# A change to a kernel

A Trainium2 kernel in raw Bass. Each change is traced through the code before it is run; then its result is given, and at the end why.

## The inputs

From the reference program:

~~~python
kernel_name = 'mk_flamingo_gated_d2_seqx_r4_6bc519'
~~~

The reference program's inputs, by name, type and shape:

~~~text
x: float32 [8, 512, 256]
ctx_1024: float32 [8, 512, 256]
fside_BxSx4_0: float32 [8, 512, 4]
g_xattn: float32 [2]
g_ffn: float32 [2]
L0_xattn_Wq: float32 [1024, 256]
L0_xattn_bq: float32 [1024]
L0_xattn_Wk: float32 [1024, 256]
L0_xattn_bk: float32 [1024]
L0_xattn_Wv: float32 [1024, 256]
L0_xattn_bv: float32 [1024]
L0_xattn_Wo: float32 [256, 1024]
L0_xattn_bo: float32 [256]
L0_xattn_Wg: float32 [16, 16]
L0_xattn_bg: float32 [16]
L0_ffn_in_proj_w: float32 [768, 256]
L0_ffn_in_proj_b: float32 [768]
L0_ffn_out_proj_w: float32 [256, 256]
L0_ffn_out_proj_b: float32 [256]
L0_ffn_ln1_g: float32 [256]
L0_ffn_ln1_b: float32 [256]
L0_ffn_ln2_g: float32 [256]
L0_ffn_ln2_b: float32 [256]
L0_ffn_wg: float32 [256, 8]
L0_ffn_w1: float32 [8, 256, 1024]
L0_ffn_b1: float32 [8, 1024]
L0_ffn_w2: float32 [8, 1024, 256]
L0_ffn_b2: float32 [8, 256]
L1_xattn_WQ: float32 [256, 256]
L1_xattn_bQ: float32 [256]
L1_xattn_WK: float32 [256, 256]
L1_xattn_bK: float32 [256]
L1_xattn_WV: float32 [256, 256]
L1_xattn_bV: float32 [256]
L1_xattn_Wl: float32 [256, 2048]
L1_xattn_bl: float32 [256]
L1_ffn_W_fc: float32 [1024, 256]
L1_ffn_W_proj: float32 [256, 1024]
~~~

## The kernel

This version passes the check below. Parts that the changes do not touch are left out, as marked.

~~~python
import math
from contextlib import ExitStack, contextmanager
import numpy as np
import concourse.bass as bass
from concourse import mybir
F32 = mybir.dt.float32
F16 = mybir.dt.float16
ALU = mybir.AluOpType
ACT = mybir.ActivationFunctionType
AXIS_X = mybir.AxisListType.X
P = 128
B, S, D = 8, 512, 256
C = D // P
T = B * S
H0, DK = 16, 64
PAIRS = H0 // 2
HG = H0 // 4
QB = S // P
NT = S // 32
KT = S // P
HM, DM = 4, 64
E, FF = 8, 1024
CAP = T // E
WAVE = 1000.0
TURN = 6.283185
ROUND = 12582912.0
WSCALE = 64.0
CLIP = 1e-6
EPS = 1e-5
MASKED = -1e30
SEP = 9
class Mark:
    def __init__(self, sem, value, order=0):
        self.sem, self.value, self.order = sem, value, order
def latest(marks):
    by_sem = {}
    for m in marks:
        if m is not None and (m.sem not in by_sem or by_sem[m.sem].order < m.order):
            by_sem[m.sem] = m
    return by_sem.values()
class Counter:
    def __init__(self, nc, name, table, prime=0):
        self.name, self.sem, self.table = name, nc.alloc_semaphore(name), table
        self.base, self.k, self.frames = prime, 0, []
        self.total = 0
    def enter(self, loop, i):
        per = self.table["per"].get((loop, self.name), 1)
        self.frames.append((loop, self.base, self.k, per, self.total))
        self.base, self.k = (self.base + self.k) + i * per if per else self.base + self.k, 0
    def leave(self, rounds):
        loop, base, k, _, _ = self.frames.pop()
        per = self.table["new_per"][(loop, self.name)] = self.k
        self.base, self.k = base, k + rounds * per
    def mark(self, ins, name=None, step=1):
        ins.then_inc(self.sem, step)
        self.k += step
        self.total += step
        if name is not None:
            self.table["new_names"][(self.name, name)] = self.k
        return Mark(self.sem, self.base + self.k, self.total)
    def now(self):
        return Mark(self.sem, self.base + self.k, self.total)
    def before(self, name):
        per, entered = self.frames[-1][3:]
        k = self.table["names"].get((self.name, name), 1) - per
        return Mark(self.sem, self.base + k, entered + k)
class Engine:
    def __init__(self, nc, name, eng, table, prime):
        self.e = eng
        self.count = Counter(nc, name, table, prime)
        if prime:
            eng.sem_inc(self.count.sem, prime)
    def wait(self, *marks):
        for m in latest(marks):
            self.e.wait_ge(m.sem, m.value)
    def __call__(self, ins_of, *marks, name=None):
        self.wait(*marks)
        return self.count.mark(ins_of(self.e), name)
def build(nc, table, io):
    o = io.__getitem__
    PRIME = 1200
# ... lines 82 to 85 left out
    dmas = {}
    def dma_counter(name):
        if name not in dmas:
            dmas[name] = Counter(nc, "dma_" + name, table)
            assert not loops, name
        return dmas[name]
    loops = []
    @contextmanager
    def loop(name, n):
        with nc.Fori(0, n) as i:
            loops.append(name)
            every = [pe.count, act.count, dve.count, pool.count, *dmas.values()]
            for c in every:
                c.enter(name, i)
            yield i
            for c in every:
                c.leave(n)
            loops.pop()
    def load(name, dst, src, *marks, eng=None):
        q = eng or nc.sync
        for m in latest(marks):
            q.wait_ge(m.sem, m.value)
        return dma_counter(name).mark(q.dma_start(dst, src), step=16)
    for name in ("const", "wx", "x", "xres", "ctx", "x1out", "z", "w1", "w2", "b1", "wb", "x1in", "ctx1", "out"):
        dma_counter(name)
    def barrier():
        nc.all_engine_barrier()
    def sb(ctx, name, shape, dt=F32):
        return ctx.enter_context(nc.sbuf_tensor(name, shape, dt))
    x1_dram = nc.dram_tensor("x1_scratch", (B, C, P, S), F32, kind="Internal").ap()
    with ExitStack() as top:
        bank = [top.enter_context(nc.psum_tensor(f"bank{i}", [P, 512], F32)) for i in range(8)]
        ident = sb(top, "ident", [P, P])
# ... lines 119 to 123 left out
        def col(name, c=0):
            k = COLS.index((name, c))
            return cols[:, k:k + 1]
        load("const", ident[:, :], o("ident"))
        load("const", cols[:, :], o("cols"))
        c_in = load("const", gates[:, :], o("gates").partition_broadcast(P))
# ... lines 130 to 133 left out
        TX0, TX1, TF0, TF1 = (tanh_g[:, i:i + 1] for i in range(4))
        def matmul(out, pairs, *marks, name=None):
            pe.wait(*marks)
            for n, (lhsT, rhs) in enumerate(pairs):
                last = nc.tensor.matmul(out, lhsT, rhs, start=(n == 0), stop=(n == len(pairs) - 1))
            return pe.count.mark(last, name)
        def interleave(*streams):
            left = list(streams)
            while left:
                for pair in list(left):
                    for _ in range(pair[1]):
                        if next(pair[0], left) is left:
                            left.remove(pair)
                            break
        def layernorm(src, dst, sq, std, mean_ps, var_ps, ready, free, scale=None, shift=None,
                      shaped=lambda a: a):
            out = []
            for _ in layernorm_steps(src, dst, sq, std, mean_ps, var_ps, ready, free, scale, shift, shaped, out):
                pass
            return out
        def layernorm_steps(src, dst, sq, std, mean_ps, var_ps, ready, free, scale=None, shift=None,
                            shaped=lambda a: a, out=None):
            m_mean = matmul(mean_ps, [(ones_mean[:, :], src(c)) for c in range(C)], *ready, *free)
            yield
            m_sq = []
            for c in range(C):
                m_c = dve(lambda e: e.tensor_tensor(shaped(dst(c)), src(c), shaped(mean_ps), ALU.subtract), m_mean)
                m_sq.append(act(lambda e: e.activation(sq[:, c, :], dst(c), ACT.Square), m_c))
            yield
            m_var = matmul(var_ps, [(ones_mean[:, :], sq[:, c, :]) for c in range(C)], m_sq[-1])
            m_std = act(lambda e: e.activation(std[:, :], var_ps, ACT.Sqrt, bias=eps_col[:, 0:1]), m_var)
            yield
            m_r = dve(lambda e: e.reciprocal(std[:, :], std[:, :]), m_std)
            for c in range(C):
                m = dve(lambda e: e.tensor_tensor(dst(c), dst(c), std[:, :], ALU.mult), m_r)
                if scale is not None:
                    m = dve(lambda e: e.tensor_scalar(dst(c), dst(c), scale(c), shift(c), ALU.mult, ALU.add), m)
                out.append(m)
            yield
        with ExitStack() as ctx:
# ... lines 174 to 189 left out
            xres = sb(ctx, "xres", [P, C, S])
# ... lines 191 to 242 left out
            def load_next(b):
                load("x", xin[:, :, :], o("xT")[bass.ds(b, 1)].rearrange("o c p s -> p (o c) s"))
                load("x", box[:, :], o("boxT")[bass.ds(b, 1)].rearrange("o k s -> (o k) s"))
                load("ctx", cin[:, :, :], o("ctxT")[bass.ds(b, 1)].rearrange("o c p s -> p (o c) s"))
            def keys(banks):
                for i in range(PAIRS):
                    k = banks[i % 2]
                    m = matmul(bank[k][:, :], [(wk[:, c, i * P:(i + 1) * P], cin[:, c, :]) for c in range(C)],
                               dmas["ctx"].now(), bank_free[k])
                    bank_free[k] = act(lambda e: e.activation(kT[:, i, :], bank[k][:, :], ACT.Identity,
                                                              bias=col("bk", i)), m)
                    yield
            def values_by_key(banks):
                for i in range(2 * KT):
                    kt, n, k = i // 2, i % 2, banks[i % 2]
                    m = matmul(bank[k][:, :], [(cin[:, c, kt * P:(kt + 1) * P], wv[:, c, n * 512:(n + 1) * 512])
                                               for c in range(C)], dmas["ctx"].now(), bank_free[k])
                    bank_free[k] = act(lambda e: e.activation(vv[:, kt, n * 512:(n + 1) * 512], bank[k][:, :],
                                                              ACT.Copy), m)
                    yield
            def queries(banks, heads_read):
                m_xn = []
                yield from layernorm_steps(lambda c: xin[:, c, :], lambda c: xn[:, c, :], lnsq, std,
                                           bank[banks[0]][:, :], bank[banks[1]][:, :], [dmas["x"].now()],
                                           [bank_free[k] for k in banks], out=m_xn)
                for i in range(PAIRS):
                    k = banks[i % 2]
                    m = matmul(bank[k][:, :], [(wq[:, c, i * P:(i + 1) * P], xn[:, c, :]) for c in range(C)],
                               *m_xn, bank_free[k])
                    bank_free[k] = dve(lambda e: e.tensor_scalar(qT[:, i, :], bank[k][:, :], col("bq", i),
                                                                 DK ** -0.5, ALU.add, ALU.mult), m, *heads_read)
                    yield
# ... lines 275 to 286 left out
                def clip(j0):
                    for j in range(j0, j0 + 4):
                        m = act(lambda e: e.activation(feat32[:, j, 0, :], rb, ACT.Abs, bias=cen_b[:, 0, j:j + 1]))
                        m = dve(lambda e: e.tensor_scalar(feat32[:, j, 0, :], feat32[:, j, 0, :],
                                                          cen_b[:, 1, j:j + 1], 1e-3, ALU.mult, ALU.max), m)
                    return m
                def wrap(j0, m):
                    quad = slice(j0, j0 + 4)
                    m = dve(lambda e: e.tensor_scalar(feat32[:, quad, 0, :], feat32[:, quad, 0, :],
                                                      col("pix_freq"), None, ALU.mult), m)
                    m = dve(lambda e: e.tensor_scalar(feat32[:, quad, 1, :], feat32[:, quad, 0, :],
                                                      ROUND, -ROUND, ALU.add, ALU.add), m)
                    return dve(lambda e: e.tensor_tensor(feat32[:, quad, 0, :], feat32[:, quad, 0, :],
                                                         feat32[:, quad, 1, :], ALU.subtract), m)
# ... lines 301 to 375 left out
            def block_diagonals(g, q, *marks):
                s = g % 2
                act.wait(*marks)
                for h in range(2):
                    rows = slice(64 * h, 64 * h + 64)
                    src = qT[rows, 2 * g:2 * g + 2, bass.ds(q * P, P)].rearrange("p a (j i) -> p a j i", i=32)
                    act(lambda e: e.activation(qbd[rows, s, :, :, 32 * h:32 * h + 32], src, ACT.Copy))
                for h in range(4):
                    rows = slice(32 * h, 32 * h + 32)
                    src = sepA[rows, g, bass.ds(q * P, P)].rearrange("p (j i) -> p j i", i=32)
                    m = act(lambda e: e.activation(abd[rows, s, :, 32 * h:32 * h + 32], src, ACT.Copy))
                return m
            def transition(done, b):
                read = []
                last = project_out(done, read) if done is not None else iter(())
                next(last, None)
                interleave((features(b, [4, 5]), 2), (keys([2, 3]), 1), (last, 1), (values_by_key([4, 5]), 1),
                           (queries([6, 7], read), 1))
                block_diagonals(0, 0, dve.count.now())
                if done is not None:
                    m = dmas["x1out"].now()
                    nc.sync.wait_ge(m.sem, m.value)
                barrier()
            def attention_tiles():
                with loop("qblock", QB) as q:
                    NTILE = HG * QB
# ... lines 402 to 406 left out
                    def finish_tile(t):
                        s = t % 2
                        free = m_TR[t - 2] if t >= 2 else pe.count.before(f"tr{t + 14}")
                        m_stt[t] = dve(lambda e: e.scalar_tensor_tensor(
                            pb[:, s, :], Gb[s][:, :], CLIP * WSCALE, eb[:, s, :], ALU.max, ALU.mult,
                            accum_out=small[:, s, 0:1]), m_G[t], m_exp[t], free, name=f"stt{t}")
                        m = dve(lambda e: e.reciprocal(small[:, s, 1:2], small[:, s, 0:1]), m_stt[t])
                        m_P[t] = dve(lambda e: e.tensor_scalar(pb[:, s, :], pb[:, s, :], small[:, s, 1:2], None,
                                                               ALU.mult), m, name=f"P{t}")
# ... lines 416 to 490 left out
            def attention():
                attention_tiles()
                barrier()
            def tiles_of(b, more):
                load("xres", xres[:, :, :], o("xT")[bass.ds(b, 1)].rearrange("o c p s -> p (o c) s"))
                if more:
                    load_next(b + 1)
                attention()
# ... lines 499 to 506 left out
            nc.sync.wait_ge(dmas["x1out"].now().sem, dmas["x1out"].now().value)
            barrier()
        with ExitStack() as outer:
# ... lines 510 to 520 left out
                sq = sb(ctx, "sq", [P, C, 512])
# ... lines 522 to 632 left out
            with ExitStack() as ctx:
# ... lines 634 to 638 left out
                NTT = T // P
# ... lines 640 to 646 left out
                dve(lambda e: e.memset(ones[:, :], 1.0))
                nc.sync.wait_ge(m_w.sem, m_w.value)
                barrier()
                with loop("logits", B) as b:
                    for c in range(C):
                        m = dve(lambda e: e.tensor_copy(ys[:, c, :], y1T[:, c, bass.ds(b * S, S)]),
                                pe.count.before("lg"), name="ys")
                    pe.wait(m, dve.count.before("lgc"))
                    for t in range(KT):
                        for c in range(C):
# ... lines 657 to 663 left out
                def chain(ins_of):
                    return dve(ins_of, dve.count.now())
# ... lines 666 to 675 left out
                m = act(lambda e: e.activation(wrk[:, :, :], wrk[:, :, :], ACT.Exp), m_hot)
                dve.wait(m)
                chain(lambda e: e.tensor_reduce(top1[:, :, 0], wrk[:, :, :], AXIS_X, ALU.add))
                chain(lambda e: e.reciprocal(top1[:, :, 0], top1[:, :, 0]))
                flat = "p t e -> p (t e)"
                m_in = matmul(bank[0][:, 0:NTT * E], [(tri[:, :], hot[:, :, :].rearrange(flat))], m_hot)
                m_tot = matmul(bank[1][:, 0:NTT * E], [(ones[:, :], hot[:, :, :].rearrange(flat))])
                dve.wait(m_tot)
                chain(lambda e: e.memset(pre[0][:, 0:1, :], 0.0))
                chain(lambda e: e.tensor_copy(pre[0][:, 1:NTT, :].rearrange(flat), bank[1][:, 0:(NTT - 1) * E]))
# ... lines 686 to 699 left out
            with ExitStack() as ctx:
                w1q = sb(ctx, "w1q", [P, C, D])
                w1k = sb(ctx, "w1k", [P, C, D])
                w1v = sb(ctx, "w1v", [P, C, D])
                wl8 = sb(ctx, "wl8", [P, 8, C, D])
                wfc = sb(ctx, "wfc", [P, C, FF])
                wpr = sb(ctx, "wpr", [P, FF // P, D])
                esel = sb(ctx, "esel", [E, E, P])
                xb = sb(ctx, "xb", [P, C, S])
                cb = sb(ctx, "cb", [P, C, S])
                cs = sb(ctx, "cs", [P, KT, E])
                cT = sb(ctx, "cT", [E, S])
                ye = sb(ctx, "ye", [P, 2, C, S])
                r = sb(ctx, "r", [P, C, S])
                yn = sb(ctx, "yn", [P, C, S])
                sq = sb(ctx, "sq2", [P, C, S])
                std = sb(ctx, "std2", [P, S])
                q1 = sb(ctx, "q1", [P, C, S])
                k1 = sb(ctx, "k1", [P, C, S])
                v1 = sb(ctx, "v1", [P, KT, D])
                p1 = sb(ctx, "p1", [P, 2, S])
                st1 = sb(ctx, "st1", [P, 2, 4])
                pT1 = sb(ctx, "pT1", [P, KT, S])
                hb = sb(ctx, "hb", [P, FF // P, S])
                tf5 = sb(ctx, "tf5", [P, 1])
                for dst, src in ((w1q, "L1q"), (w1k, "L1k"), (w1v, "L1v"), (wfc, "wfcT"), (wpr, "wprT")):
                    load("wb", dst[:, :, :], o(src).rearrange("(c p) n -> p c n", p=P))
                load("wb", wl8[:, :, :, :], o("wlT").rearrange("(h c p) n -> p h c n", p=P, c=C))
                m_w = load("wb", esel[:, :, :], o("esel"))
                nc.sync.wait_ge(m_w.sem, m_w.value)
                barrier()
                for h in range(1, 8):
                    dve(lambda e: e.tensor_tensor(wl8[:, 0], wl8[:, 0], wl8[:, h], ALU.add), dve.count.now())
                dve(lambda e: e.tensor_scalar(tf5[:, :], TF1, 0.2, None, ALU.mult))
                wls = wl8[:, 0]
                with loop("layer1", B) as b:
                    barrier()
                    x_in = load("x1in", xb[:, :, :], x1_dram[bass.ds(b, 1)].rearrange("o c p s -> p (o c) s"))
                    c_in = load("ctx1", cb[:, :, :], o("ctxT")[bass.ds(b, 1)].rearrange("o c p s -> p (o c) s"))
                    m = dve(lambda e: e.tensor_copy(cs[:, :, :], coef[:, bass.ds(b * KT, KT), :]))
                    pe.wait(m)
                    for t in range(KT):
                        last = nc.tensor.transpose(bank[0][0:E, t * P:(t + 1) * P], cs[:, t, :], ident[:, :])
                    m = pe.count.mark(last)
                    m_cT = act(lambda e: e.activation(cT[:, :], bank[0][0:E, :], ACT.Copy), m)
                    acc = [bank[6], bank[7]]
                    pe.wait(m_cT)
                    for c in range(C):
                        nc.tensor.matmul(acc[c][:, :], b12[:, c * P:(c + 1) * P], cT[:, :], start=True, stop=False)
                    m_w, m_a = {}, {}
                    yv = [y1T[:, c, bass.ds(b * S, S)] for c in range(C)]
                    def weigh(x):
                        k = x % 2
                        m = matmul(bank[k][:, :], [(esel[:, x, :], cT[:, :])], m_w.get(x - 2), m_cT)
                        for c in range(C):
                            m_w[x] = dve(lambda e: e.tensor_tensor(ye[:, k, c, :], yv[c], bank[k][:, :], ALU.mult),
                                         m, m_a.get(x - 2))
                    weigh(0)
                    for x in range(E):
                        if x + 1 < E:
                            weigh(x + 1)
                        pe.wait(m_w[x])
                        for c in range(C):
                            for i in range(C):
                                last = nc.tensor.matmul(acc[c][:, :], w12[:, x, i, c * P:(c + 1) * P],
                                                        ye[:, x % 2, i, :], start=False,
                                                        stop=(x == E - 1 and i == C - 1))
                        m_a[x] = pe.count.mark(last)
                    for c in range(C):
                        m = dve(lambda e: e.tensor_tensor(r[:, c, :], yv[c], acc[c][:, :], ALU.add), m_a[E - 1])
                    m_y = layernorm(lambda c: r[:, c, :], lambda c: yn[:, c, :], sq, std, bank[0][:, :],
                                    bank[1][:, :], [m], [], lambda c: col("ln2_g", c), lambda c: col("ln2_b", c))
                    dve.wait(x_in)
                    for c in range(C):
                        m = dve(lambda e: e.scalar_tensor_tensor(xb[:, c, :], yn[:, c, :], TF0, xb[:, c, :],
                                                                 ALU.mult, ALU.add), m_y[c])
                    free = {}
                    for c in range(C):
                        mk = matmul(bank[2 + c][:, :], [(w1k[:, i, c * P:(c + 1) * P], cb[:, i, :])
                                                        for i in range(C)], c_in)
                        free[2 + c] = act(lambda e: e.activation(k1[:, c, :], bank[2 + c][:, :], ACT.Identity,
                                                                 bias=col("L1bk", c)), mk)
                    for kt in range(KT):
                        k = 4 + kt % 2
                        mv = matmul(bank[k][:, 0:D], [(cb[:, i, kt * P:(kt + 1) * P], w1v[:, i, :])
                                                      for i in range(C)], free.get(k))
                        free[k] = act(lambda e: e.activation(v1[:, kt, :], bank[k][:, 0:D], ACT.Copy), mv)
                    m_n = layernorm(lambda c: xb[:, c, :], lambda c: yn[:, c, :], sq, std, bank[0][:, :],
                                    bank[1][:, :], [m], [])
                    for c in range(C):
                        mq = matmul(bank[2 + c][:, :], [(w1q[:, i, c * P:(c + 1) * P], yn[:, i, :])
                                                        for i in range(C)], *m_n, free[2 + c])
                        m_q = dve(lambda e: e.tensor_scalar(q1[:, c, :], bank[2 + c][:, :], col("L1bq", c),
                                                            D ** -0.5, ALU.add, ALU.mult), mq)
                    m_S, m_e, m_tr, m_ev = {}, {}, {}, {}
                    for t in range(QB):
                        s = t % 2
                        m_S[t] = matmul(bank[s][:, :], [(q1[:, c, t * P:(t + 1) * P], k1[:, c, :])
                                                        for c in range(C)], m_q, m_e.get(t - 2))
                        m = dve(lambda e: e.tensor_reduce(st1[:, s, 0:1], bank[s][:, :], AXIS_X, ALU.max), m_S[t],
                                m_e.get(t - 2))
                        m = dve(lambda e: e.tensor_scalar(st1[:, s, 1:2], st1[:, s, 0:1], -1.0, None, ALU.mult), m)
                        m_e[t] = act(lambda e: e.activation(p1[:, s, :], bank[s][:, :], ACT.Exp,
                                                            bias=st1[:, s, 1:2], accum_out=st1[:, s, 2:3]),
                                     m, m_tr.get(t - 2))
                        m = dve(lambda e: e.reciprocal(st1[:, s, 3:4], st1[:, s, 2:3]), m_e[t])
                        m = dve(lambda e: e.tensor_scalar(p1[:, s, :], p1[:, s, :], st1[:, s, 3:4], None,
                                                          ALU.mult), m)
                        pe.wait(m, m_ev.get(t - 2), free.get(4 + s))
                        for kt in range(KT):
                            last = nc.tensor.transpose(bank[4 + s][:, kt * P:(kt + 1) * P],
                                                       p1[:, s, kt * P:(kt + 1) * P], ident[:, :])
                        m_tr[t] = pe.count.mark(last)
                        m_ev[t] = act(lambda e: e.activation(
                            pT1[:, :, t * P:(t + 1) * P],
                            bank[4 + s][:, :].rearrange("p (k i) -> p k i", k=KT), ACT.Copy), m_tr[t])
                    zT = sq
                    for c in range(C):
                        m = matmul(bank[6 + c][:, :], [(v1[:, kt, c * P:(c + 1) * P], pT1[:, kt, :])
                                                       for kt in range(KT)], m_ev[3])
                        m_zz = dve(lambda e: e.tensor_scalar(zT[:, c, :], bank[6 + c][:, :], col("L1bv", c), None,
                                                             ALU.add), m)
                    for c in range(C):
                        m = matmul(bank[c][:, :], [(wls[:, i, c * P:(c + 1) * P], zT[:, i, :])
                                                   for i in range(C)], m_zz)
                        m = dve(lambda e: e.tensor_scalar(yn[:, c, :], bank[c][:, :], col("L1bl", c), TX1,
                                                          ALU.add, ALU.mult), m)
                        m_x3 = dve(lambda e: e.tensor_tensor(xb[:, c, :], xb[:, c, :], yn[:, c, :], ALU.add), m)
                    m_n = layernorm(lambda c: xb[:, c, :], lambda c: yn[:, c, :], sq, std, bank[6][:, :],
                                    bank[7][:, :], [m_x3], [])
                    free = {}
                    m_h = []
                    for i in range(FF // P):
                        k = 2 + i % 2
                        m = matmul(bank[k][:, :], [(wfc[:, c, i * P:(i + 1) * P], yn[:, c, :]) for c in range(C)],
                                   *m_n, free.get(k))
                        m = free[k] = act(lambda e: e.activation(hb[:, i, :], bank[k][:, :], ACT.Relu), m)
                        m_h.append(dve(lambda e: e.tensor_tensor(hb[:, i, :], hb[:, i, :], hb[:, i, :],
                                                                 ALU.mult), m))
                    mem, cur, cnt = yn, r, sq
                    for c in range(C):
                        m = matmul(bank[4 + c][:, :], [(wpr[:, i, c * P:(c + 1) * P], hb[:, i, :])
                                                       for i in range(FF // P)], m_h[-1])
                        m_y = dve(lambda e: e.tensor_copy(cur[:, c, :], bank[4 + c][:, :]), m)
                        m = dve(lambda e: e.tensor_copy(mem[:, c, :], bank[4 + c][:, :]), m)
                    dve(lambda e: e.tensor_scalar(cnt[:, :, :], mem[:, :, :], 1.0, None, ALU.is_gt),
                        dve.count.now())
                    mv, cv, yv2, kv = (a[:, :, :].rearrange("p c s -> p (c s)") for a in (mem, cur, q1, cnt))
                    for _ in range(4):
                        dve(lambda e: e.scalar_tensor_tensor(yv2, mv, 0.9, cv, ALU.mult, ALU.add),
                            dve.count.now())
                        dve(lambda e: e.scalar_tensor_tensor(mv, mv, 1.0, yv2, ALU.is_gt, ALU.subtract,
                                                             reverse1=True), dve.count.now())
                        dve(lambda e: e.scalar_tensor_tensor(kv, mv, 1.0, kv, ALU.is_gt, ALU.add),
                            dve.count.now())
                    m = dve(lambda e: e.scalar_tensor_tensor(xb[:, :, :], cnt[:, :, :], tf5[:, 0:1], xb[:, :, :],
                                                             ALU.mult, ALU.add), dve.count.now())
                    out_m = load("out", o("out")[bass.ds(b, 1)].rearrange("o c p s -> p (o c) s"), xb[:, :, :], m)
                    nc.sync.wait_ge(out_m.sem, out_m.value)
                    barrier()
COLS = [(n, c) for n, k in (("bq", 8), ("bk", 8), ("bv", 8), ("bo", 2), ("b_in", 6), ("b_out", 2),
# ... lines 861 to 864 left out
def shape_constants():
# ... lines 866 to 868 left out
    const = {"ident": np.eye(P, dtype=f), "fold": (p[:, None] % 32 == p[None, :] % 32).astype(f),
             "tri": (p[:, None] <= p[None, :]).astype(f),
             "rank": np.tile(np.arange(E, 0, -1, dtype=f), (P, 1)),
             "mask": np.where(p[:, None] % 16 == p[None, :] % 16, 0.0, MASKED).astype(f)}
    esel = np.zeros((E, E, P), f)
    for e in range(E):
        esel[e, e, :] = 1.0
    const["esel"] = esel
# ... lines 877 to 879 left out
    col = {}
# ... lines 881 to 899 left out
def kernel(**inputs):
# ... lines 901 to 903 left out
    const, col = shape_constants()
    def chunks(a):
        return a.reshape(-1, P).T
    def features_first(a):
        return np.ascontiguousarray(a.transpose(0, 2, 1)).reshape(B, C, P, S)
# ... lines 909 to 947 left out
    def program(table):
        nc = bacc.Bacc("TRN2", target_bir_lowering=False, num_devices=1)
        io = {k: nc.dram_tensor("in_" + k, a.shape, mybir.dt.from_np(a.dtype), kind="ExternalInput").ap()
              for k, a in arrays.items()}
        io["out"] = nc.dram_tensor("out_0", (B, C, P, S), F32, kind="ExternalOutput").ap()
        build(nc, table, io)
        return nc
# ... lines 955 to 964 left out
~~~

## The check

Each version is built for the chip and then run in the instruction-level simulator with its race detector on. The run must end, and the outputs must be finite and agree with the reference within bounds. A version can fail by a data race, a semaphore race, a deadlock, NaN or inf, wrong values, a read of memory that it has not written, or a refusal by the build. The simulator fills memory that was never written with NaN and refuses most reads of bytes that still belong to an earlier tile.

## Change 1, to the kernel above

~~~diff
--- before.py
+++ after.py
@@ -106,7 +106,8 @@
         for m in latest(marks):
             q.wait_ge(m.sem, m.value)
         return dma_counter(name).mark(q.dma_start(dst, src), step=16)
-    for name in ("const", "wx", "x", "xres", "ctx", "x1out", "z", "w1", "w2", "b1", "wb", "x1in", "ctx1", "out"):
+    for name in ("const", "wx", "x", "xres", "ctx", "x1out", "z", "w1", "w2", "b1", "wb", "x1in0", "x1in1", "ctx10", "ctx11",
+                 "out"):
         dma_counter(name)
     def barrier():
         nc.all_engine_barrier()
@@ -701,48 +702,57 @@
                 w1q = sb(ctx, "w1q", [P, C, D])
                 w1k = sb(ctx, "w1k", [P, C, D])
                 w1v = sb(ctx, "w1v", [P, C, D])
-                wl8 = sb(ctx, "wl8", [P, 8, C, D])
+                wls = sb(ctx, "wls", [P, C, D])
                 wfc = sb(ctx, "wfc", [P, C, FF])
                 wpr = sb(ctx, "wpr", [P, FF // P, D])
-                esel = sb(ctx, "esel", [E, E, P])
-                xb = sb(ctx, "xb", [P, C, S])
-                cb = sb(ctx, "cb", [P, C, S])
-                cs = sb(ctx, "cs", [P, KT, E])
-                cT = sb(ctx, "cT", [E, S])
-                ye = sb(ctx, "ye", [P, 2, C, S])
-                r = sb(ctx, "r", [P, C, S])
-                yn = sb(ctx, "yn", [P, C, S])
-                sq = sb(ctx, "sq2", [P, C, S])
-                std = sb(ctx, "std2", [P, S])
-                q1 = sb(ctx, "q1", [P, C, S])
-                k1 = sb(ctx, "k1", [P, C, S])
-                v1 = sb(ctx, "v1", [P, KT, D])
-                p1 = sb(ctx, "p1", [P, 2, S])
-                st1 = sb(ctx, "st1", [P, 2, 4])
-                pT1 = sb(ctx, "pT1", [P, KT, S])
-                hb = sb(ctx, "hb", [P, FF // P, S])
                 tf5 = sb(ctx, "tf5", [P, 1])
+                tmp, cnt = (sb(ctx, name, [P, C * S]) for name in ("spike_tmp", "spike_cnt"))
+                def flat(a):
+                    return a[:, :, :].rearrange("p c s -> p (c s)")
+                class Stream:
+                    def __init__(self, n):
+                        self.n, self.bank = n, bank[4 * n:4 * n + 4]
+                        for name, shape in (("xb", [P, C, S]), ("cb", [P, C, S]), ("cs", [P, KT, E]),
+                                            ("cT", [E, S]), ("wide", [P, 4, S]), ("yn", [P, C, S]),
+                                            ("sq", [P, C, S]), ("std", [P, S]), ("q1", [P, C, S]),
+                                            ("k1", [P, C, S]), ("v1", [P, KT, D]), ("st1", [P, 2, 4]),
+                                            ("pT1", [P, KT, S]), ("x3", [P, C, S]), ("y", [P, C, S]),
+                                            ("mem", [P, C, S])):
+                            self.__dict__[name] = sb(ctx, f"{name}_{n}", shape)
+                        self.spikes_done = None
+                streams = [Stream(0), Stream(1)]
+                wl_in = streams[0].wide, streams[0].pT1
                 for dst, src in ((w1q, "L1q"), (w1k, "L1k"), (w1v, "L1v"), (wfc, "wfcT"), (wpr, "wprT")):
                     load("wb", dst[:, :, :], o(src).rearrange("(c p) n -> p c n", p=P))
-                load("wb", wl8[:, :, :, :], o("wlT").rearrange("(h c p) n -> p h c n", p=P, c=C))
-                m_w = load("wb", esel[:, :, :], o("esel"))
+                wl_dram = o("wlT").rearrange("(h c p) n -> p h c n", p=P, c=C)
+                wl8 = []
+                for i, part in enumerate(wl_in):
+                    v = part[:, :, :].rearrange("p h (c n) -> p h c n", c=C)
+                    m_w = load("wb", v, wl_dram[:, 4 * i:4 * i + 4])
+                    wl8 += [v[:, h] for h in range(4)]
                 nc.sync.wait_ge(m_w.sem, m_w.value)
                 barrier()
-                for h in range(1, 8):
-                    dve(lambda e: e.tensor_tensor(wl8[:, 0], wl8[:, 0], wl8[:, h], ALU.add), dve.count.now())
+                dve(lambda e: e.tensor_tensor(wls[:, :, :], wl8[0], wl8[1], ALU.add))
+                for h in range(2, 8):
+                    dve(lambda e: e.tensor_tensor(wls[:, :, :], wls[:, :, :], wl8[h], ALU.add), dve.count.now())
                 dve(lambda e: e.tensor_scalar(tf5[:, :], TF1, 0.2, None, ALU.mult))
-                wls = wl8[:, 0]
-                with loop("layer1", B) as b:
-                    barrier()
-                    x_in = load("x1in", xb[:, :, :], x1_dram[bass.ds(b, 1)].rearrange("o c p s -> p (o c) s"))
-                    c_in = load("ctx1", cb[:, :, :], o("ctxT")[bass.ds(b, 1)].rearrange("o c p s -> p (o c) s"))
+                barrier()
+                def layer1(st, b):
+                    xb, cb, cs, cT, yn, sq, std, q1, k1, v1, st1, pT1 = (
+                        st.xb, st.cb, st.cs, st.cT, st.yn, st.sq, st.std, st.q1, st.k1, st.v1, st.st1, st.pT1)
+                    bk, free = st.bank, [None] * 4
+                    x_in = load(f"x1in{st.n}", xb[:, :, :], x1_dram[bass.ds(b, 1)].rearrange("o c p s -> p (o c) s"))
+                    c_in = load(f"ctx1{st.n}", cb[:, :, :],
+                                o("ctxT")[bass.ds(b, 1)].rearrange("o c p s -> p (o c) s"))
                     m = dve(lambda e: e.tensor_copy(cs[:, :, :], coef[:, bass.ds(b * KT, KT), :]))
                     pe.wait(m)
                     for t in range(KT):
-                        last = nc.tensor.transpose(bank[0][0:E, t * P:(t + 1) * P], cs[:, t, :], ident[:, :])
+                        last = nc.tensor.transpose(bk[0][0:E, t * P:(t + 1) * P], cs[:, t, :], ident[:, :])
                     m = pe.count.mark(last)
-                    m_cT = act(lambda e: e.activation(cT[:, :], bank[0][0:E, :], ACT.Copy), m)
-                    acc = [bank[6], bank[7]]
+                    m_cT = act(lambda e: e.activation(cT[:, :], bk[0][0:E, :], ACT.Copy), m)
+                    yield
+                    acc = bk[2:4]
+                    ye = [st.wide[:, 0:2, :], st.wide[:, 2:4, :]]
                     pe.wait(m_cT)
                     for c in range(C):
                         nc.tensor.matmul(acc[c][:, :], b12[:, c * P:(c + 1) * P], cT[:, :], start=True, stop=False)
@@ -750,9 +760,9 @@
                     yv = [y1T[:, c, bass.ds(b * S, S)] for c in range(C)]
                     def weigh(x):
                         k = x % 2
-                        m = matmul(bank[k][:, :], [(esel[:, x, :], cT[:, :])], m_w.get(x - 2), m_cT)
+                        m = matmul(bk[k][:, :], [(ident[0:E, x:x + 1].to_broadcast([E, P]), cT[:, :])], m_w.get(x - 2), m_cT)
                         for c in range(C):
-                            m_w[x] = dve(lambda e: e.tensor_tensor(ye[:, k, c, :], yv[c], bank[k][:, :], ALU.mult),
+                            m_w[x] = dve(lambda e: e.tensor_tensor(ye[k][:, c, :], yv[c], bk[k][:, :], ALU.mult),
                                          m, m_a.get(x - 2))
                     weigh(0)
                     for x in range(E):
@@ -762,101 +772,172 @@
                         for c in range(C):
                             for i in range(C):
                                 last = nc.tensor.matmul(acc[c][:, :], w12[:, x, i, c * P:(c + 1) * P],
-                                                        ye[:, x % 2, i, :], start=False,
+                                                        ye[x % 2][:, i, :], start=False,
                                                         stop=(x == E - 1 and i == C - 1))
                         m_a[x] = pe.count.mark(last)
-                    for c in range(C):
-                        m = dve(lambda e: e.tensor_tensor(r[:, c, :], yv[c], acc[c][:, :], ALU.add), m_a[E - 1])
-                    m_y = layernorm(lambda c: r[:, c, :], lambda c: yn[:, c, :], sq, std, bank[0][:, :],
-                                    bank[1][:, :], [m], [], lambda c: col("ln2_g", c), lambda c: col("ln2_b", c))
+                        yield
+                    r = ye[0]
+                    for c in range(C):
+                        m = free[2 + c] = dve(lambda e: e.tensor_tensor(r[:, c, :], yv[c], acc[c][:, :], ALU.add),
+                                              m_a[E - 1])
+                    def context():
+                        for c in range(C):
+                            mk = matmul(bk[2 + c][:, :], [(w1k[:, i, c * P:(c + 1) * P], cb[:, i, :])
+                                                          for i in range(C)], c_in, free[2 + c])
+                            free[2 + c] = act(lambda e: e.activation(k1[:, c, :], bk[2 + c][:, :], ACT.Identity,
+                                                                     bias=col("L1bk", c)), mk)
+                            yield
+                        for kt in range(KT):
+                            k = 2 + kt % 2
+                            mv = matmul(bk[k][:, 0:D], [(cb[:, i, kt * P:(kt + 1) * P], w1v[:, i, :])
+                                                        for i in range(C)], free[k])
+                            free[k] = act(lambda e: e.activation(v1[:, kt, :], bk[k][:, 0:D], ACT.Copy), mv)
+                            yield
+                    context_part = context()
+                    m_y = []
+                    for _ in layernorm_steps(lambda c: r[:, c, :], lambda c: yn[:, c, :], sq, std, bk[0][:, :],
+                                             bk[1][:, :], [m], [m_w[E - 1]], lambda c: col("ln2_g", c),
+                                             lambda c: col("ln2_b", c), out=m_y):
+                        next(context_part, None)
+                        yield
                     dve.wait(x_in)
                     for c in range(C):
                         m = dve(lambda e: e.scalar_tensor_tensor(xb[:, c, :], yn[:, c, :], TF0, xb[:, c, :],
                                                                  ALU.mult, ALU.add), m_y[c])
-                    free = {}
-                    for c in range(C):
-                        mk = matmul(bank[2 + c][:, :], [(w1k[:, i, c * P:(c + 1) * P], cb[:, i, :])
-                                                        for i in range(C)], c_in)
-                        free[2 + c] = act(lambda e: e.activation(k1[:, c, :], bank[2 + c][:, :], ACT.Identity,
-                                                                 bias=col("L1bk", c)), mk)
-                    for kt in range(KT):
-                        k = 4 + kt % 2
-                        mv = matmul(bank[k][:, 0:D], [(cb[:, i, kt * P:(kt + 1) * P], w1v[:, i, :])
-                                                      for i in range(C)], free.get(k))
-                        free[k] = act(lambda e: e.activation(v1[:, kt, :], bank[k][:, 0:D], ACT.Copy), mv)
-                    m_n = layernorm(lambda c: xb[:, c, :], lambda c: yn[:, c, :], sq, std, bank[0][:, :],
-                                    bank[1][:, :], [m], [])
-                    for c in range(C):
-                        mq = matmul(bank[2 + c][:, :], [(w1q[:, i, c * P:(c + 1) * P], yn[:, i, :])
-                                                        for i in range(C)], *m_n, free[2 + c])
-                        m_q = dve(lambda e: e.tensor_scalar(q1[:, c, :], bank[2 + c][:, :], col("L1bq", c),
-                                                            D ** -0.5, ALU.add, ALU.mult), mq)
-                    m_S, m_e, m_tr, m_ev = {}, {}, {}, {}
-                    for t in range(QB):
+                    m_n = []
+                    for _ in layernorm_steps(lambda c: xb[:, c, :], lambda c: yn[:, c, :], sq, std, bk[0][:, :],
+                                             bk[1][:, :], [m], [], out=m_n):
+                        next(context_part, None)
+                        yield
+                    for _ in context_part:
+                        pass
+                    for c in range(C):
+                        mq = matmul(bk[c][:, :], [(w1q[:, i, c * P:(c + 1) * P], yn[:, i, :]) for i in range(C)],
+                                    *m_n)
+                        m_q = dve(lambda e: e.tensor_scalar(q1[:, c, :], bk[c][:, :], col("L1bq", c), D ** -0.5,
+                                                            ALU.add, ALU.mult), mq)
+                    m_v = act.count.now()
+                    yield
+                    m_S, m_e, m_tr, m_ev, m_p = {}, {}, {}, {}, {}
+                    p1 = cb
+                    def softmax(t):
                         s = t % 2
-                        m_S[t] = matmul(bank[s][:, :], [(q1[:, c, t * P:(t + 1) * P], k1[:, c, :])
-                                                        for c in range(C)], m_q, m_e.get(t - 2))
-                        m = dve(lambda e: e.tensor_reduce(st1[:, s, 0:1], bank[s][:, :], AXIS_X, ALU.max), m_S[t],
+                        m_S[t] = matmul(bk[s][:, :], [(q1[:, c, t * P:(t + 1) * P], k1[:, c, :])
+                                                      for c in range(C)], m_q, m_v, m_e.get(t - 2))
+                        m = dve(lambda e: e.tensor_reduce(st1[:, s, 0:1], bk[s][:, :], AXIS_X, ALU.max), m_S[t],
                                 m_e.get(t - 2))
                         m = dve(lambda e: e.tensor_scalar(st1[:, s, 1:2], st1[:, s, 0:1], -1.0, None, ALU.mult), m)
-                        m_e[t] = act(lambda e: e.activation(p1[:, s, :], bank[s][:, :], ACT.Exp,
+                        m_e[t] = act(lambda e: e.activation(p1[:, s, :], bk[s][:, :], ACT.Exp,
                                                             bias=st1[:, s, 1:2], accum_out=st1[:, s, 2:3]),
                                      m, m_tr.get(t - 2))
+                    def normalise(t):
+                        s = t % 2
                         m = dve(lambda e: e.reciprocal(st1[:, s, 3:4], st1[:, s, 2:3]), m_e[t])
-                        m = dve(lambda e: e.tensor_scalar(p1[:, s, :], p1[:, s, :], st1[:, s, 3:4], None,
-                                                          ALU.mult), m)
-                        pe.wait(m, m_ev.get(t - 2), free.get(4 + s))
+                        m_p[t] = dve(lambda e: e.tensor_scalar(p1[:, s, :], p1[:, s, :], st1[:, s, 3:4], None,
+                                                               ALU.mult), m)
+                    def turn(t):
+                        s = t % 2
+                        pe.wait(m_p[t], free[2 + s])
                         for kt in range(KT):
-                            last = nc.tensor.transpose(bank[4 + s][:, kt * P:(kt + 1) * P],
+                            last = nc.tensor.transpose(bk[2 + s][:, kt * P:(kt + 1) * P],
                                                        p1[:, s, kt * P:(kt + 1) * P], ident[:, :])
                         m_tr[t] = pe.count.mark(last)
-                        m_ev[t] = act(lambda e: e.activation(
+                        m_ev[t] = free[2 + s] = act(lambda e: e.activation(
                             pT1[:, :, t * P:(t + 1) * P],
-                            bank[4 + s][:, :].rearrange("p (k i) -> p k i", k=KT), ACT.Copy), m_tr[t])
+                            bk[2 + s][:, :].rearrange("p (k i) -> p k i", k=KT), ACT.Copy), m_tr[t])
+                    for t in range(QB):
+                        softmax(t)
+                        yield
+                        normalise(t)
+                        if t:
+                            turn(t - 1)
+                        yield
+                    turn(QB - 1)
+                    yield
                     zT = sq
                     for c in range(C):
-                        m = matmul(bank[6 + c][:, :], [(v1[:, kt, c * P:(c + 1) * P], pT1[:, kt, :])
-                                                       for kt in range(KT)], m_ev[3])
-                        m_zz = dve(lambda e: e.tensor_scalar(zT[:, c, :], bank[6 + c][:, :], col("L1bv", c), None,
+                        m = matmul(bk[c][:, :], [(v1[:, kt, c * P:(c + 1) * P], pT1[:, kt, :])
+                                                 for kt in range(KT)], m_ev[QB - 1], m_e[QB - 2 + c])
+                        m_zz = dve(lambda e: e.tensor_scalar(zT[:, c, :], bk[c][:, :], col("L1bv", c), None,
                                                              ALU.add), m)
-                    for c in range(C):
-                        m = matmul(bank[c][:, :], [(wls[:, i, c * P:(c + 1) * P], zT[:, i, :])
-                                                   for i in range(C)], m_zz)
-                        m = dve(lambda e: e.tensor_scalar(yn[:, c, :], bank[c][:, :], col("L1bl", c), TX1,
+                        yield
+                    x3 = st.x3
+                    for c in range(C):
+                        m = matmul(bk[2 + c][:, :], [(wls[:, i, c * P:(c + 1) * P], zT[:, i, :])
+                                                     for i in range(C)], m_zz, free[2 + c])
+                        m = dve(lambda e: e.tensor_scalar(yn[:, c, :], bk[2 + c][:, :], col("L1bl", c), TX1,
                                                           ALU.add, ALU.mult), m)
-                        m_x3 = dve(lambda e: e.tensor_tensor(xb[:, c, :], xb[:, c, :], yn[:, c, :], ALU.add), m)
-                    m_n = layernorm(lambda c: xb[:, c, :], lambda c: yn[:, c, :], sq, std, bank[6][:, :],
-                                    bank[7][:, :], [m_x3], [])
-                    free = {}
-                    m_h = []
+                        free[2 + c] = m
+                        m_x3 = dve(lambda e: e.tensor_tensor(x3[:, c, :], xb[:, c, :], yn[:, c, :], ALU.add), m,
+                                   st.spikes_done)
+                    yield
+                    m_n = []
+                    yield from layernorm_steps(lambda c: x3[:, c, :], lambda c: yn[:, c, :], sq, std, bk[0][:, :],
+                                               bk[1][:, :], [m_x3], [], out=m_n)
+                    hb, m_h, m_pr = st.wide, {}, {}
+                    def project(i):
+                        pe.wait(m_h[i], free[2], free[3])
+                        for c in range(C):
+                            last = nc.tensor.matmul(bk[2 + c][:, :], wpr[:, i, c * P:(c + 1) * P], hb[:, i % 4, :],
+                                                    start=(i == 0), stop=(i == FF // P - 1))
+                        m_pr[i] = pe.count.mark(last)
                     for i in range(FF // P):
-                        k = 2 + i % 2
-                        m = matmul(bank[k][:, :], [(wfc[:, c, i * P:(i + 1) * P], yn[:, c, :]) for c in range(C)],
-                                   *m_n, free.get(k))
-                        m = free[k] = act(lambda e: e.activation(hb[:, i, :], bank[k][:, :], ACT.Relu), m)
-                        m_h.append(dve(lambda e: e.tensor_tensor(hb[:, i, :], hb[:, i, :], hb[:, i, :],
-                                                                 ALU.mult), m))
-                    mem, cur, cnt = yn, r, sq
-                    for c in range(C):
-                        m = matmul(bank[4 + c][:, :], [(wpr[:, i, c * P:(c + 1) * P], hb[:, i, :])
-                                                       for i in range(FF // P)], m_h[-1])
-                        m_y = dve(lambda e: e.tensor_copy(cur[:, c, :], bank[4 + c][:, :]), m)
-                        m = dve(lambda e: e.tensor_copy(mem[:, c, :], bank[4 + c][:, :]), m)
-                    dve(lambda e: e.tensor_scalar(cnt[:, :, :], mem[:, :, :], 1.0, None, ALU.is_gt),
-                        dve.count.now())
-                    mv, cv, yv2, kv = (a[:, :, :].rearrange("p c s -> p (c s)") for a in (mem, cur, q1, cnt))
-                    for _ in range(4):
-                        dve(lambda e: e.scalar_tensor_tensor(yv2, mv, 0.9, cv, ALU.mult, ALU.add),
-                            dve.count.now())
-                        dve(lambda e: e.scalar_tensor_tensor(mv, mv, 1.0, yv2, ALU.is_gt, ALU.subtract,
-                                                             reverse1=True), dve.count.now())
-                        dve(lambda e: e.scalar_tensor_tensor(kv, mv, 1.0, kv, ALU.is_gt, ALU.add),
-                            dve.count.now())
-                    m = dve(lambda e: e.scalar_tensor_tensor(xb[:, :, :], cnt[:, :, :], tf5[:, 0:1], xb[:, :, :],
-                                                             ALU.mult, ALU.add), dve.count.now())
-                    out_m = load("out", o("out")[bass.ds(b, 1)].rearrange("o c p s -> p (o c) s"), xb[:, :, :], m)
-                    nc.sync.wait_ge(out_m.sem, out_m.value)
+                        k = i % 2
+                        m = matmul(bk[k][:, :], [(wfc[:, c, i * P:(i + 1) * P], yn[:, c, :]) for c in range(C)],
+                                   *m_n, m_h.get(i - 2))
+                        m = act(lambda e: e.activation(hb[:, i % 4, :], bk[k][:, :], ACT.Relu), m,
+                                m_pr.get(i - 4))
+                        m_h[i] = dve(lambda e: e.tensor_tensor(hb[:, i % 4, :], hb[:, i % 4, :], hb[:, i % 4, :],
+                                                               ALU.mult), m)
+                        if i:
+                            project(i - 1)
+                        yield
+                    project(FF // P - 1)
+                    for c in range(C):
+                        dve(lambda e: e.tensor_copy(st.y[:, c, :], bk[2 + c][:, :]), m_pr[FF // P - 1])
+                def spikes(st, b):
+                    y, mem = flat(st.y), flat(st.mem)
+                    now = dve.count.now
+                    dve(lambda e: e.tensor_scalar(cnt[:, :], y, 1.0, None, ALU.is_gt), now())
+                    for n in range(4):
+                        old = mem if n else y
+                        dve(lambda e: e.scalar_tensor_tensor(tmp[:, :], old, 0.9, y, ALU.mult, ALU.add), now())
+                        yield
+                        dve(lambda e: e.scalar_tensor_tensor(mem, old, 1.0, tmp[:, :], ALU.is_gt, ALU.subtract,
+                                                             reverse1=True), now())
+                        yield
+                        dve(lambda e: e.scalar_tensor_tensor(cnt[:, :], mem, 1.0, cnt[:, :], ALU.is_gt, ALU.add),
+                            now())
+                        yield
+                    m = dve(lambda e: e.scalar_tensor_tensor(flat(st.x3), cnt[:, :], tf5[:, 0:1], flat(st.x3),
+                                                             ALU.mult, ALU.add), now())
+                    st.spikes_done = load("out", o("out")[bass.ds(b, 1)].rearrange("o c p s -> p (o c) s"),
+                                          st.x3[:, :, :], m)
+                def both_spikes(done):
+                    for st in streams:
+                        yield from spikes(st, 2 * done + st.n)
+                def pair(n, done):
+                    a, b = (layer1(st, 2 * n + st.n) for st in streams)
+                    sp = both_spikes(done) if done is not None else iter(())
+                    for _ in range(LAG):
+                        next(a)
+                        next(sp, None)
+                    interleave((a, 1), (b, 1), (sp, 1))
+                    m = dmas["out"].now()
+                    if done is not None:
+                        nc.sync.wait_ge(m.sem, m.value)
+                    for st in streams:
+                        st.spikes_done = None
                     barrier()
+                pair(0, None)
+                with loop("layer1", B // 2 - 1) as n:
+                    pair(n + 1, n)
+                for _ in both_spikes(B // 2 - 1):
+                    pass
+                m = dmas["out"].now()
+                nc.sync.wait_ge(m.sem, m.value)
+                barrier()
+LAG = 8
 COLS = [(n, c) for n, k in (("bq", 8), ("bk", 8), ("bv", 8), ("bo", 2), ("b_in", 6), ("b_out", 2),
                             ("ln1_g", 2), ("ln1_b", 2), ("ln2_g", 2), ("ln2_b", 2), ("L1bq", 2), ("L1bk", 2),
                             ("L1bv", 2), ("L1bl", 2), ("pix_freq", 1), ("sep_freq", 1), ("phase1", 1),
@@ -870,10 +951,6 @@
              "tri": (p[:, None] <= p[None, :]).astype(f),
              "rank": np.tile(np.arange(E, 0, -1, dtype=f), (P, 1)),
              "mask": np.where(p[:, None] % 16 == p[None, :] % 16, 0.0, MASKED).astype(f)}
-    esel = np.zeros((E, E, P), f)
-    for e in range(E):
-        esel[e, e, :] = 1.0
-    const["esel"] = esel
     row, block = (p % 32) % SEP, (p % 32) // SEP
     used = (p % 32) < 3 * SEP
     trig = used & (row < 8)
~~~

### Trace

1. The diff in order:
 - Counter names: "x1in" and "ctx1" become x1in0, x1in1, ctx10, ctx11. "out" stays one counter.
 - Buffers: `wl8`, `esel` and the single set of layer-1 tiles go. `wls`, `tmp`, `cnt` and two `Stream` objects come, with banks 0-3 and 4-7.
 - wlT is loaded in halves into stream 0's `wide` and `pT1`.
 - The layer-1 body becomes the generator `layer1(st, b)`, with `ye`, `r` and `hb` in `wide` and `p1` in `cb`.
 - The expert selector becomes a broadcast of an `ident` column.
 - Spikes become `spikes`, run one pair later from `y`, `mem`, `x3`.
 - `pair` interleaves two streams and the spikes; the loop runs B//2-1 = 3 trips. `LAG = 8`; const "esel" is dropped.

2. Space. Each stream has ten 4096-byte tiles (xb, cb, yn, sq, q1, k1, v1, x3, y, mem), wide and pT1 of 8192, cT and std of 2048, cs 128 and st1 32: 61600. Two make 123200. Weights, tf5, tmp and cnt add 6144+2048+8192+8192+4+8192 = 32772, so 155972. The old block held about 116900. The outer tiles are partly left out, so the total cannot be formed. Visible outer uses (y1T 32768, w12 16384, small ones) leave it near but under 208 KiB. Open, mild risk.

3. Prologue. `wide` viewed as "p h (c n)" gives 4 by 2 by 256, matching `wl_dram[:, 0:4]` and then `4:8`. `m_w` is the last "wb" mark, hence the total, and sync waits for it before the barrier. The sum writes wls from parts 0 and 1, then 2..7, each behind `dve.count.now()`. The barrier after it precedes any write to `wide`. Closed.

4. Selector: `ident[0:E, x:x + 1].to_broadcast([E, P])` has value 1 on partition x only, which is what `esel[:, x, :]` held. It is fp32 SBUF with a zero step in the free dimension, and partitions come from dim 0. It is a legal-looking stationary operand, and ident is loaded at the start. The uses of "esel" in `kernel` are left out.

5. Experts. x=0 and x=1 fill ye[0], ye[1]; x=2 waits m_w[0] for the bank and m_a[0] for the slot. At x=7 the last matmul closes acc in bk[2], bk[3]. `r = ye[0]` is written after m_a[7], which follows m_a[6], ye[0]'s last read. The first layernorm takes bk[0], bk[1] after m_w[7], the later VectorE read. Closed.

6. Context part. k matmuls wait `free[2 + c]`, the mark of the r add that read acc. The v matmuls wait the previous evacuation. Six steps are split over eight layernorm yields, then drained. `m_v = act.count.now()` covers k1 and v1. Could `p1 = cb` overwrite context still being read? ScalarE writes Exp after its v1 copies, which waited for the matmuls that read cb. Closed.

7. Softmax, t=0..3. softmax(2) needs m_tr[0]; turn(0) ran in trip 1, so it exists. Bank s is rewritten after m_e[t-2], itself behind the reduce. turn waits `free[2 + s]`, refreshed by each pT1 copy. The z matmuls take bk[0], bk[1] after m_e[2], m_e[3]. The wls matmuls wait free[2], free[3] from turns 2 and 3. Closed.

8. Feed-forward. hb has four slots in wide: Relu i waits m_pr[i-4], and project(i-4) was traced in trip i-3. Bank k waits m_h[i-2], behind the Relu read. Project uses start at i=0 and stop at i=7 in two separate banks. y is copied after m_pr[7]. Closed.

9. Spike order in the trace. layer1 yields: 1, 8, 4, 4, 1, 8, 1, 2, so the x3 writes stand in next number 30. Spikes yield 12 per stream: stream 0's store is issued at sp's next 13, stream 1's at 25. When `a` takes next 30, sp has had 29; for `b` it has had more. So `st.spikes_done` is set for both streams at x3, and y is read long before its rewrite. tmp and cnt are shared, but every step waits `now()`. Closed.

10. Semaphore of the stores. In one loop trip both stores go through `load("out", ...)`: one semaphore, marks base+16 for stream 0 and base+32 for stream 1. Stream 0's x3 add waits `st.spikes_done`, thus out >= base+16. Can stream 1's store be in flight then? Its only wait is on VectorE's final spike op, traced at sp step 25, before the x3 add in VectorE's queue. Nothing in `load` makes the second store wait for the first. So by the time VectorE waits for base+16, both DMAs may be adding to the semaphore, and increments of stream 1's store can help meet the wait.

11. Does queue order close it? Both are on sync. The Trainium skill's page on DMA says that completion is not FIFO per issuing engine, and that two DMAs in flight on one semaphore can satisfy a wait for the first before it has landed. The protected access is the write of stream 0's x3 while its store may still be reading it. The trip-end wait on `dmas["out"].now()` is at base+32, the sum, and is sound, but it comes after the x3 write. The x1in and ctx1 counters were split per stream; "out" was not. Not closed.

12. Deadlock: each wait names an instruction traced earlier, and sync's wait for out comes last in the trip, after both stores. No cycle. Pair 0 has done=None, so spikes_done is None and x3 needs no wait. The final spikes run after the loop and are waited for in full.

13. Weighing: space and the left-out lines of `kernel` are open but without positive evidence. The only fault that follows from printed lines is the intermediate wait on the shared "out" semaphore in loop trips, met by two unordered increments. A semaphore race is expected first; the doubt is whether the detector orders two stores from one queue.

Verdict before the run: it fails with a semaphore race (chance of passing: 38 in 100).

### Result

The version failed with a semaphore race.

~~~text
SemaphoreRace: DVE (I-7769) waits for semaphore $119 dma_out >= 16, which can be met by SP (I-7149) (incremented it to 16) and also by SP (I-7634) (incremented it to 32): on hardware the wait may pass after either.
~~~

## Trying a fix

Steps 10 and 11 found this fault: dma_out >= 16 is the wait for stream 0's store, I-7149 and I-7634 are the two stores, and $119 is their shared counter. Each stream needs its own store counter, and both waits on the total must then cover both counters.

~~~diff
--- before.py
+++ after.py
@@ -108,5 +108,5 @@
         return dma_counter(name).mark(q.dma_start(dst, src), step=16)
     for name in ("const", "wx", "x", "xres", "ctx", "x1out", "z", "w1", "w2", "b1", "wb", "x1in0", "x1in1", "ctx10", "ctx11",
-                 "out"):
+                 "out0", "out1"):
         dma_counter(name)
     def barrier():
@@ -912,5 +912,5 @@
                     m = dve(lambda e: e.scalar_tensor_tensor(flat(st.x3), cnt[:, :], tf5[:, 0:1], flat(st.x3),
                                                              ALU.mult, ALU.add), now())
-                    st.spikes_done = load("out", o("out")[bass.ds(b, 1)].rearrange("o c p s -> p (o c) s"),
+                    st.spikes_done = load(f"out{st.n}", o("out")[bass.ds(b, 1)].rearrange("o c p s -> p (o c) s"),
                                           st.x3[:, :, :], m)
                 def both_spikes(done):
@@ -924,7 +924,8 @@
                         next(sp, None)
                     interleave((a, 1), (b, 1), (sp, 1))
-                    m = dmas["out"].now()
                     if done is not None:
-                        nc.sync.wait_ge(m.sem, m.value)
+                        for st in streams:
+                            m = dmas[f"out{st.n}"].now()
+                            nc.sync.wait_ge(m.sem, m.value)
                     for st in streams:
                         st.spikes_done = None
@@ -935,6 +936,7 @@
                 for _ in both_spikes(B // 2 - 1):
                     pass
-                m = dmas["out"].now()
-                nc.sync.wait_ge(m.sem, m.value)
+                for st in streams:
+                    m = dmas[f"out{st.n}"].now()
+                    nc.sync.wait_ge(m.sem, m.value)
                 barrier()
 LAG = 8
~~~

Each store counter now gets one increment of 16 per trip, and the trip ends with a wait for both, so no other store can meet a wait for base + 16. The patch costs one more semaphore and no SBUF. The remaining risk is a fault elsewhere in the interleaved streams that the first message hid; the waits recounted in steps 5 to 9 give no sign of one. Chance of passing: 88 in 100.

The patched version passed the check.

The run confirms that one counter per stream removes the ambiguity for which the wait was refused and that no other fault shows in this check; the patched version was not run on a chip. The patch cures the fault: each semaphore has one store in flight, and both are waited for before the barrier. It costs one more semaphore and gives up nothing of the change: both stores may still overlap, and no wait between them was added.

## Why change 1 failed

The deciding rule is the message's: a wait that either of two increments can meet proves neither. The Trainium skill's DMA page agrees for two DMAs in flight on one semaphore. If half the SDMA engines finish both stores, the count is 16 while others still read x3, so a chip could send out partly overwritten x3 (not run). The earlier kernel issued one store per trip and waited for it on sync.

The trace in hindsight. The forecast was right. Step 10 decided it, with base+16 against base+32 on one semaphore, and step 11 shut off queue order as an excuse.

One count is false, in step 9: "sp has had 29", and for `b` "it has had more". The spike generator returns in its 25th next, and `interleave` then removes it, so it has had 25 in both cases. The conclusion that `spikes_done` is set for both streams stands.

The patched version keeps the selector and the buffers, so it settles for this check the open space of step 2 and the left-out "esel" uses of step 4. Both steps had rested on left-out lines.

To carry over. When one loop body becomes two interleaved streams, check every DMA counter that both streams use: a wait for the first of two DMAs in flight on one semaphore is unsound, although a wait for their sum is sound.
